# Expert-phase slot buffers moved into the freed key rows, late modulation moved to the Vector engine, tail loads and stores split over two DMA queues, and step schedule retuned

A Trainium2 kernel in raw Bass, reviewed for correctness before it was run.

## The reference

~~~python
import numpy as np
import jax
import jax.numpy as jnp
def _softmax(x, axis=-1):
    return jax.nn.softmax(x, axis=axis)
def _gelu(x):
    return jax.nn.gelu(x, approximate=True)
def _silu(x):
    return jax.nn.silu(x)
def _sigmoid(x):
    return jax.nn.sigmoid(x)
def _layernorm(x, axis=-1, eps=1e-05):
    m = jnp.mean(x, axis=axis, keepdims=True)
    v = jnp.var(x, axis=axis, keepdims=True)
    return (x - m) / jnp.sqrt(v + eps)
def _scatter_add(tgt, idx, src, axis=0):
    return tgt.at[idx].add(src)
def _segment_sum(src, seg, n):
    return jax.ops.segment_sum(src, seg, n)
kernel_name = 'mk_adaln_d1_jaxref_r8_9ca452'
def setup_inputs(seed: int=0):
    np.random.seed(seed)
    _w = jnp.asarray
    def _L0_attn_setup():
        import jax, jax.numpy as jnp
        import numpy as np
        B, T, C, H = (2, 256, 128, 16)
        D_K = C // H
        key = jax.random.key(seed)
        kx, kq, kk, kv, ko = jax.random.split(key, 5)
        std_qkv = (2.0 / (C + H * D_K)) ** 0.5
        std_o = (2.0 / (H * D_K + C)) ** 0.5
        return {'x': jax.random.normal(kx, (B, T, C), dtype=jnp.float32), 'Q': jax.random.normal(kq, (C, H, D_K), dtype=jnp.float32) * std_qkv, 'K': jax.random.normal(kk, (C, H, D_K), dtype=jnp.float32) * std_qkv, 'V': jax.random.normal(kv, (C, H, D_K), dtype=jnp.float32) * std_qkv, 'O': jax.random.normal(ko, (H * D_K, C), dtype=jnp.float32) * std_o}
    _L0_attn_in = _L0_attn_setup()
    def _L0_ffn_setup():
        import jax, jax.numpy as jnp
        import numpy as np
        E = 8
        K = 2
        CAP_FACTOR = 1.0
        key = jax.random.key(seed)
        ks = jax.random.split(key, 5)
        B, T, C, H = (4, 256, 128, 512)
        x = jax.random.normal(ks[0], (B, T, C), dtype=jnp.float32)
        Wr = jax.random.normal(ks[1], (C, E), dtype=jnp.float32) * 0.02
        br = jnp.zeros((E,), jnp.float32)
        W1 = jax.random.normal(ks[2], (E, C, H), dtype=jnp.float32) * 0.02
        b1 = jnp.zeros((E, H), jnp.float32)
        W2 = jax.random.normal(ks[3], (E, H, C), dtype=jnp.float32) * 0.02
        b2 = jnp.zeros((E, C), jnp.float32)
        return {'x': x, 'Wr': Wr, 'br': br, 'W1': W1, 'b1': b1, 'W2': W2, 'b2': b2}
    _L0_ffn_in = _L0_ffn_setup()
    _L0_c = _w((lambda *s: np.random.randn(*s).astype(np.float32) * 0.05)(8, 128))
    _L0_wmod = _w((lambda *s: np.random.randn(*s).astype(np.float32) * 0.05)(128, 6 * 128) * 128 ** (-0.5))
    _d = {'L0_attn_x': _L0_attn_in['x'], 'L0_attn_Q': _L0_attn_in['Q'], 'L0_attn_K': _L0_attn_in['K'], 'L0_attn_V': _L0_attn_in['V'], 'L0_attn_O': _L0_attn_in['O'], 'L0_ffn_Wr': _L0_ffn_in['Wr'], 'L0_ffn_br': _L0_ffn_in['br'], 'L0_ffn_W1': _L0_ffn_in['W1'], 'L0_ffn_b1': _L0_ffn_in['b1'], 'L0_ffn_W2': _L0_ffn_in['W2'], 'L0_ffn_b2': _L0_ffn_in['b2'], 'L0_c': _L0_c, 'L0_wmod': _L0_wmod}
    _x0 = _d['L0_attn_x']
    _d['L0_attn_x'] = jax.random.normal(jax.random.fold_in(jax.random.key(seed), 1), (8, 512, 128), dtype=_x0.dtype)
    del _x0
    return _d
def reference(L0_attn_x, L0_attn_Q, L0_attn_K, L0_attn_V, L0_attn_O, L0_ffn_Wr, L0_ffn_br, L0_ffn_W1, L0_ffn_b1, L0_ffn_W2, L0_ffn_b2, L0_c, L0_wmod):
    def _L0_attn_ref(x, Q, K, V, O):
        import jax, jax.numpy as jnp
        import numpy as np
        B, T, C, H = (2, 256, 128, 16)
        D_K = C // H
        d_k = Q.shape[-1]
        q = jnp.einsum('btc,chd->bhtd', x, Q)
        k = jnp.einsum('btc,chd->bhtd', x, K)
        v = jnp.einsum('btc,chd->bhtd', x, V)
        w = jnp.einsum('bhtd,bhzd->bhtz', q, k) * d_k ** 0.5
        t = w.shape[-1]
        mask = jnp.tril(jnp.ones((t, t), dtype=bool))
        w = jnp.where(mask, w, -jnp.inf)
        w = jax.nn.softmax(w, axis=-1)
        o = jnp.einsum('bhtz,bhzd->bhtd', w, v)
        b, h, tt, dk = o.shape
        o = jnp.transpose(o, (0, 2, 1, 3)).reshape(b, tt, h * dk)
        return jnp.einsum('bti,ic->btc', o, O)
    def _L0_ffn_ref(x, Wr, br, W1, b1, W2, b2):
        import jax, jax.numpy as jnp
        import numpy as np
        E = 8
        K = 2
        CAP_FACTOR = 1.0
        B, T, C = x.shape
        N = B * T
        xf = x.reshape(N, C)
        logits = xf @ Wr + br
        topv, topi = jax.lax.top_k(logits, K)
        gates = jax.nn.softmax(topv, axis=-1)
        rw = jnp.zeros((N, E), xf.dtype).at[jnp.arange(N)[:, None], topi].set(gates)
        cap = int(N * K / E * CAP_FACTOR)
        sel = jax.nn.one_hot(topi, E, dtype=jnp.int32).sum(1)
        rank = jnp.cumsum(sel, axis=0) - sel
        keep = (sel > 0) & (rank < cap)
        tok = jnp.broadcast_to(jnp.arange(N, dtype=jnp.int32)[:, None], (N, E))
        eid = jnp.broadcast_to(jnp.arange(E, dtype=jnp.int32)[None, :], (N, E))
        rank_c = jnp.where(keep, rank, cap)
        buf = jnp.full((E, cap), N, dtype=jnp.int32)
        buf = buf.at[eid, rank_c].set(tok, mode='drop')
        xpad = jnp.concatenate([xf, jnp.zeros((1, C), xf.dtype)], axis=0)
        xg = xpad[buf]
        h = jax.nn.gelu(jnp.einsum('ecd,edh->ech', xg, W1) + b1[:, None, :], approximate=False)
        out = jnp.einsum('ech,ehd->ecd', h, W2) + b2[:, None, :]
        rw_pad = jnp.concatenate([rw, jnp.zeros((1, E), rw.dtype)], axis=0)
        w = rw_pad[buf, jnp.arange(E, dtype=jnp.int32)[:, None]]
        weighted = out * w[..., None]
        final = jnp.zeros((N + 1, C), xf.dtype).at[buf.reshape(-1)].add(weighted.reshape(-1, C))
        return final[:N].reshape(B, T, C)
    x = L0_attn_x
    mod = (_silu(L0_c) @ L0_wmod).reshape(L0_c.shape[0], 6, 1, -1)
    sa, ca, ga, sb, cb, gb = (mod[:, 0], mod[:, 1], mod[:, 2], mod[:, 3], mod[:, 4], mod[:, 5])
    ga = (2 * (ga >= 0) - 1) * jnp.maximum(jnp.abs(ga), 0.25)
    gb = (2 * (gb >= 0) - 1) * jnp.maximum(jnp.abs(gb), 0.25)
    h = _layernorm(x, axis=-1) * (1 + ca) + sa
    x = x + ga * _L0_attn_ref(h, L0_attn_Q, L0_attn_K, L0_attn_V, L0_attn_O)
    h = _layernorm(x, axis=-1) * (1 + cb) + sb
    x = x + gb * _L0_ffn_ref(h, L0_ffn_Wr, L0_ffn_br, L0_ffn_W1, L0_ffn_b1, L0_ffn_W2, L0_ffn_b2)
    return x
_drawn_inputs = setup_inputs
def setup_inputs(seed=0):
    import zlib
    import numpy as np
    out = dict(_drawn_inputs(seed))
    spreads = {'L0_ffn_br': (0.0, 0.498), 'L0_ffn_b1': (0.0, 0.8), 'L0_ffn_b2': (0.0, 0.588)}
    factors = {'L0_ffn_Wr': 4.224, 'L0_ffn_W1': 7.452, 'L0_ffn_W2': 6.787}
    for name, (base, spread) in spreads.items():
        noise = np.random.default_rng([zlib.crc32(name.encode()), seed]).standard_normal(out[name].shape)
        drawn = base * np.exp(spread * noise) if base else spread * noise
        out[name] = jnp.asarray(drawn.astype(out[name].dtype))
    for name, factor in factors.items():
        out[name] = (out[name] * factor).astype(out[name].dtype)
    return out
~~~

## The kernel before

This version passed the check below.

Parts that the change does not touch are left out, as marked.

~~~python
from contextlib import ExitStack
from itertools import count
import concourse.bass as bass
from concourse import mybir
F32 = mybir.dt.float32
BF16 = mybir.dt.bfloat16
U32 = mybir.dt.uint32
ALU = mybir.AluOpType
ACT = mybir.ActivationFunctionType
AX = mybir.AxisListType
P = 128
B, T, C, H = 8, 512, 128, 16
D = C // H
NT = T // P
N = B * T
E = 8
FF = 512
NF = FF // P
CAP = N * 2 // E
ROW = 2 * C + 2
MOD, H2, GATE, DEST = slice(0, C), slice(C, 2 * C), 2 * C, 2 * C + 1
FAR = 1.0e6
NEG = -3.0e38
NEG_EXP = -1.0e30
EPS = 1e-5
SCALE = float(D) ** 0.5
HALVES = 2
HH = H // HALVES
ORDER = [0, 2, 4, 6, 1, 3, 5, 7]
PARTS = 3
QROWS = PARTS * D
SROWS = PARTS * QROWS
MROW = SROWS
LROWS = SROWS + PARTS
LOADS = 16 * 2 * PARTS
KPARTS = 2 * PARTS - 1
LOWS = 7
TILES = [(e, 0) for e in range(LOWS)] + [(e, 1) for e in range(LOWS)] + [(e, k) for e in range(LOWS, E) for k in range(2)]
LOAD_OF = [sum(TILES[i][0] != TILES[i - 1][0] for i in range(1, t + 1)) for t in range(2 * E)]
UNITS = ([(0, p, 1) for p in range(8)] + [(1, p, 1) for p in range(8)]
         + [(2, p, 2) for p in range(0, 8, 2)] + [(3, p, 4) for p in range(0, 8, 4)])
UH = len(UNITS)
UB = HALVES * UH
GROUPS = [range(0, 4), range(4, 8), range(8, 12), range(12, 16), range(16, 20), range(20, 22)]
GB = HALVES * len(GROUPS)
SRING = 3
TRING = 3
PRING = UH // 2
FILLS = 32
ZEROS = 8
SLOTS = 5
PAUSE_FROM = 5
FILL_AT = [UB + 44 + 3 * i for i in range(FILLS)] + [UB + 154 + 13 * i for i in range(ZEROS)]
def width(kind):
    return T - P * kind
def group_of(u):
    return [n for n, g in enumerate(GROUPS) if u in g][0]
def ring(s, n):
    return s % n if s < UB - UB % n else s - (UB - UB % n)
def ring_before(s, n):
    for back in range(1, UB):
        if ring((s - back) % UB, n) == ring(s, n):
            return (1, s - back + UB) if s < back else (0, s - back)
SCORE, SHIFT = UB, 88
OUT = SHIFT + UB
ROUTE = OUT + UB
LAST = ROUTE + 56
# ... lines 68 to 73 left out
PV_AT = [SHIFT + g for g in (8, 12, 13, 23, 23, 25, 27, 34, 34, 44, 45, 46)]
AT = {
# ... lines 76 to 79 left out
    "m1": SHIFT + 6, "m1_copy": SHIFT + 5, "mrow1": SHIFT + 7, "gate_wo": SHIFT + 24, "o0": SHIFT + 26,
    "o0_T": SHIFT + 31, "on0": [SHIFT + 33, SHIFT + 34, SHIFT + 34], "o1": OUT + 3, "o1_T": OUT + 8,
    "on1": [OUT + 7, OUT + 8, OUT + 8], "o_T": OUT + 13, "oT": OUT + 13, "proj": OUT + 25, "x1": OUT + 25,
    "gb": OUT + 10, "stat2": OUT + 26, "mean2": OUT + 26, "dev2": OUT + 28, "norm2": OUT + 35, "h2a": OUT + 44,
    "h2b": OUT + 45, "row_b": OUT + 40, "h2_T": OUT + 40, "h2": OUT + 39, "logit": OUT + 42, "gexp": ROUTE + 6,
    "rank": ROUTE + 11, "ids": ROUTE + 9, "qstore": 12, "kstore": 14,
}
R_LOG = 42
R_TOP1, R_LOG2, R_TOP2, R_GAP = (42, 42, 43, 43, 44), 45, (47, 47, 48, 48, 49), 50
R_SEL, R_SWAP, R_IDS, R_DEN, R_ONE, R_TWO, R_RANK = 51, 50, 54, 53, 54, 63, 54
SCATTER_AT = [ROUTE + g for g in (17, 21, 34, 34, 37, 47, 48, 52)]
SOON = {"norm2": 11, "h2a": 18, "h2b": 18, "row_b": 18, "h2_T": 18, "h2": 17, "logit": 15, "gexp": 16,
    "rank": 21, "ids": 17, "oT": 1, "proj": 12, "x1": 11, "stat2": 12, "mean2": 9, "dev2": 12, "o_T": 1}
ROUTE_SOON = 14
SCATTER6_AT = [ROUTE + g for g in (-2, -1, 1, 5, 8, 8, 9, 9)]
SCATTER5_AT = [ROUTE + g for g in (16, 20, 21, 23, 24, 26, 28, 30)]
FIRST_TILES = 6
SLOT_T_AT = [28, 31, 43, 45, 67, 72, 73]
UP_AT = [31, 40, 46, 70, 70, 74]
DOWN_AT = [44, 62, 68, 72, 85]
TABLE_AT = 31
GELU_AT = [32, 45, 51, 67, 67, 75]
COPY_AT = [24, 32, 45, 50, 68, 71, 75]
FINISH_AT = [66, 66, 68, 78, 78]
SEND_AT = [92, 98, 98, 98]
SLOT_IN_AT = 6
LAST_GB = 6
WARM_AT = []
M_USES = {
    "m1": ("m_copied", 2, 2), "o1_T": ("o_norm", 4, 4), "rank": ("r_carry", 1, 1), "o_T": ("oT_copied", 1, 1),
    "h1_T": ("h1_ready", 1, 1), "q": ("qr", 1, 1), "k": ("kr", 1, 1), "proj": ("x1_done", 1, 1),
    "v": ("v_copied", 1, 1), "o0_T": ("o_norm", 4, 2), "m0": ("m_copied", 2, 1), "h2_T": ("h2T_copied", 1, 1),
    "logit": ("r_log", 1, 1),
}
EARLY, EARLY2 = 29, 4
CLEAR, ROWS_OUT, MODULATE, REST = 47, 84, 26, 50
AHEAD = ("stat1", "mean1", "dev1", "norm1", "h1_T", "h1", "q", "q1", "qr", "q2", "q3", "k", "k1", "kr", "k2", "k3",
         "qstore", "kstore", "load0")
FIRST = {"v": 28, "v_copy": 28, "load1": AT["load0"] + 1}
def place(name, b):
    if b == 0 and name in FIRST:
        return FIRST[name]
    return AT[name] + UB * b - ((0, EARLY, EARLY2)[b] if b < 3 and name in AHEAD else 0)        - (SOON.get(name, 0) if b == B - 2 else 0) + (LAST_GB if name == "gb" and b == B - 1 else 0)
def at(n, name):
    for b in range(B):
        if place(name, b) == n:
            return b
    return None
def route_step(n, b):
    return n - OUT - UB * b + (ROUTE_SOON if b == B - 2 else 0)
def scatter_place(b, z):
    return (SCATTER6_AT if b == B - 2 else SCATTER5_AT if b == B - 3 else SCATTER_AT)[z] + UB * b
# ... lines 132 to 138 left out
def adaln_moe_kernel(nc, x, wq, wk, wv, wo, wr, br, w1, b1, w2, b2, cT, wmod, out):
    ctx = ExitStack()
    with ctx:
        def sb(name, shape, dt=F32):
            return ctx.enter_context(nc.sbuf_tensor(name, shape, dt))
        def sem(name):
            return ctx.enter_context(nc.semaphore(name))
        modd = nc.dram_tensor("mod_dram", [B, 4 * C], F32).ap()
        qd = nc.dram_tensor("q_dram", [2, PARTS, P, T], BF16).ap()
        kd = nc.dram_tensor("k_dram", [2, KPARTS, P, T], BF16).ap()
        slots = nc.dram_tensor("slots_dram", [E * CAP, ROW], F32).ap()
        picks = nc.dram_tensor("picks_dram", [2 * N, C], F32).ap()
        xall = sb("xall", [P, B, NT, C])
        modB = sb("modB", [P, B, 4 * C])
        qrows = sb("qrows", [P, 2, H, T], BF16)
        krows = sb("krows", [P, 2, H, T], BF16)
        prob = sb("prob", [P, PRING, T])
        vpad = sb("vpad", [P, 2, NT, H, 32])
        wq_sb = sb("wq_sb", [P, C])
        wk_sb = sb("wk_sb", [P, C])
        wv_sb = sb("wv_sb", [P, C])
        wo_sb = sb("wo_sb", [P, C])
# ... lines 161 to 237 left out
        myslot = sb("myslot", [P, 2, NT])
        over = sb("over", [P, 2, NT])
        index = sb("index", [P, 2, 2, NT], U32)
        qf = qrows[:, :, :, :].rearrange("p a h t -> p (a h t)").bitcast(F32)
        kf = krows[:, :, :, :].rearrange("p a h t -> p (a h t)").bitcast(F32)
        hid = qf[:, 0:2 * NF * T].rearrange("p (a k t) -> p a k t", a=2, k=NF)
        slotT = qf[:, 4096:4096 + 2 * T].rearrange("p (a t) -> p a t", a=2)
        ysum = qf[:, 5120:5120 + T].rearrange("p (j c) -> p j c", j=NT)
        yout = qf[:, 5632:5632 + 4 * T].rearrange("p (a j c) -> p a j c", a=4, j=NT)
        two = kf.rearrange("p (b k j c) -> p b k j c", b=B, k=2, j=NT)
        slotin = prob[:, :, :].rearrange("p a t -> p (a t)")[:, 0:SLOTS * NT * ROW]\
            .rearrange("p (a j c) -> p a j c", a=SLOTS, j=NT)
        dest = sb("dest", [P, 8, NT], U32)
        ps = ctx.enter_context(nc.psum_tensor("ps", [P, 8, T], F32))
        SB_, TB, OB, M = 0, SRING, SRING + TRING, SRING + TRING + 1
        mb = ps[:, M, :].bitcast(BF16)
        names = """maskrow_set x0_in x1_in x_in wqkv_in wo_in mod_w_in route_w_in b_in prefilled zeroed mod_stored modB_in
        c_exp c_set modT_mm modrow_mm mod_T mod_row mod_sgn mod_abs mod_max mod_out
        consts ident0 ones_set ones_in vpad_set
        s1_bn s1_var s1_v s1_rstd s1_norm s1_tr h1_ready
        q_mm k_mm v_mm v_copied q1 q2 q3 qr k1 k2 k3 kr v_placed
        q_stored k_stored half0_loaded0 half0_loaded1 half1_loaded0 half1_loaded1
        scored maxed n1 nr n2 n3 m_tr m_copied mrow0_in mrow1_in
        shifted expd masked pved o_copied o_tr o_rec o_norm oT_tr oT_copied proj_mm wo_ga x1_done
        s2_bn s2_var s2_v s2_rstd s2_norm h2_a h2_b rows_b0 rows_b1 h2T_tr h2T_copied logit_mm
        r_log r_top1 r_eq1 r_pick1 r_best1 r_swap r_hot1 r_log2 r_top2 r_eq2 r_pick2 r_best2 r_hot2 r_sel
        g_gap g_exp g_den g_one g_two id_set rank_mm r_rank r_carry r_prod r_myrank r_myslot
        r_ahead r_over r_index scattered0 scattered1 id_next
        w_in0 w_in1 w_in2 w_in3 slot_in0 slot_in1 slot_in2 slot_in3 slot_in4 slot_tr slot_T hid_mm hid_done y_mm y_add y_done dest_done
        picked0 picked1 picked2 picked3 gb_in0 gb_in1 paused x2_low x2 out_done""".split()
        S = {n: sem(n) for n in names}
        two_in = [sem(f"two_in{b}") for b in range(0, B, 2)]
        low_in = [sem(f"low_in{b}") for b in range(0, B, 4)]
        block = ctx.enter_context(nc.Block())
        def earlier(b, back=1):
            return b >= back
        def down_bank(n, j):
            return (5, 6, 7, 4)[j] if n == 2 * E - 1 else 4 + n % 2
        @block.sync
        def _(sp):
            sp.dma_start(xall[:, 0], x[0].rearrange("(j p) c -> p j c", p=P)).then_inc(S["x0_in"], 16)
            sp.dma_start(wq_sb[:, :], wq).then_inc(S["wqkv_in"], 16)
            sp.dma_start(wk_sb[:, :], wk).then_inc(S["wqkv_in"], 16)
            sp.dma_start(wv_sb[:, :], wv).then_inc(S["wqkv_in"], 16)
            sp.dma_start(xall[:, 1], x[1].rearrange("(j p) c -> p j c", p=P)).then_inc(S["x1_in"], 16)
            sp.wait_ge(S["ones_set"], 1)
            for z in range(2):
                sp.dma_start(krows[MROW:LROWS, z].rearrange("p h (n m) -> p (h n) m", m=P),
                             onesb[0:PARTS, None, :].to_broadcast([PARTS, H * NT, P])).then_inc(S["ones_in"], 16)
            def load_rest():
                sp.dma_start(xall[:, 2:B], x[2:B].rearrange("b (j p) c -> p b j c", p=P)).then_inc(S["x_in"], 16)
                sp.dma_start(wo_sb[:, :], wo).then_inc(S["wo_in"], 16)
                sp.dma_start(wr_sb[:, :], wr).then_inc(S["route_w_in"], 16)
# ... lines 291 to 296 left out
            def load_modulation():
                sp.wait_ge(S["mod_stored"], 16)
                sp.dma_start(modB[:, :, :], modd.partition_broadcast(P)).then_inc(S["modB_in"], 16)
            def store_queries(b):
                if earlier(b, 2):
# ... lines 302 to 333 left out
            def load_gb(b):
                if earlier(b, 2):
                    sp.wait_ge(S[f"scattered{b % 2}"], 16 * 2 * NT * (b // 2))
                else:
                    sp.wait_ge(S["modB_in"], 16)
# ... lines 339 to 341 left out
            def copy_row(b):
                sp.wait_ge(S["h2_b"], b + 1)
                if earlier(b, 2):
                    sp.wait_ge(S[f"scattered{b % 2}"], 16 * 2 * NT * (b // 2))
                sp.dma_start(rows[:, b % 2, 1, :, H2], rows[:, b % 2, 0, :, H2]).then_inc(S[f"rows_b{b % 2}"], 16)
            def load_slots(t):
                e, k = TILES[t]
                if t >= SLOTS:
                    sp.wait_ge(S["y_done"], NT * (t - SLOTS + 1))
                    sp.wait_ge(S["dest_done"], t - SLOTS + 1)
                sp.wait_ge(S["scattered0"], 16 * 2 * NT * (B // 2))
                sp.wait_ge(S["scattered1"], 16 * 2 * NT * (B // 2 - 1 + k))
                sp.dma_start(slotin[:, t % SLOTS], slots[e * CAP + k * T:e * CAP + (k + 1) * T, :]
                             .rearrange("(j p) c -> p j c", p=P)).then_inc(S[f"slot_in{t % SLOTS}"], 16)
            def load_expert(i):
                t = LOAD_OF.index(i)
                if i >= 4:
                    sp.wait_ge(S["y_mm"], LOAD_OF.index(i - 3))
                e = TILES[t][0]
                sp.dma_start(w1_sb[:, i % 4], w1[e]).then_inc(S[f"w_in{i % 4}"], 16)
                sp.dma_start(w2_sb[:, i % 4], w2[e].rearrange("(k p) c -> p k c", p=P)).then_inc(S[f"w_in{i % 4}"], 16)
            def step(n):
# ... lines 364 to 376 left out
                if b is not None:
                    if earlier(b, 2):
                        sp.wait_ge(S["shifted"], UB * (b - 2) + UH)
                    load_rows(b, 0)
                b = at(n, "mrow0")
# ... lines 382 to 387 left out
                if b is not None:
                    if earlier(b, 2):
                        sp.wait_ge(S["shifted"], UB * (b - 2) + UB)
                    load_rows(b, 1)
                if n == AT["load0"] + 2:
                    store_modulation()
                if n == REST:
                    load_rest()
                if n == ROWS_OUT:
                    load_modulation()
                if n == SHIFT + UB * (B - 1) + 6:
                    sp.wait_ge(S["pved"], GB * (B - 1))
                    load_expert(0)
                    load_expert(1)
                if n == SHIFT + UB * B + SLOT_IN_AT:
                    sp.wait_ge(S["o_copied"], 2 * B)
                    for t in range(SLOTS):
                        load_slots(t)
                        if 2 <= t < 4:
                            load_expert(t)
            for n in range(UB * (B - 1) + LAST):
                step(n)
            for t in range(4, 2 * E):
                if LOAD_OF[t] != LOAD_OF[t - 1]:
                    load_expert(LOAD_OF[t])
                if t >= SLOTS:
                    load_slots(t)
            pv = picks.rearrange("(k b p j) c -> b k p j c", k=2, b=B, p=P)
            for k, tiles in ((0, 2 * E - 2), (1, 2 * E)):
                for z in range(4):
                    sp.wait_ge(S[f"picked{z}"], 16 * NT * ((tiles + 3 - z) // 4))
                for b in range(B):
                    sp.dma_start(two[:, b, k], pv[b, k]).then_inc(two_in[b // 2] if k else low_in[b // 4], 16)
            for b in range(B):
                sp.wait_ge(S["x2"], b + 1)
                sp.dma_start(out[b].rearrange("(j p) c -> p j c", p=P), xall[:, b]).then_inc(S["out_done"], 16)
            sp.wait_ge(S["out_done"], 16 * B)
        @block.tensor
        def _(pe):
            mm = nc.tensor.matmul
            def idle_products(n, bank):
                for _ in range(n):
                    mm(ps[:, bank, :], onesb[:, :], onesb[:, None, :].to_broadcast([P, T // P, P]), start=True, stop=True)
            pe.wait_ge(S["ones_set"], 1)
# ... lines 432 to 475 left out
            def score(b, s):
# ... lines 477 to 482 left out
                if not back or earlier(b):
                    pe.wait_ge(S["maxed"], UB * (b - back) + before + 1)
                bank = ps[:, SB_ + ring(s, SRING), :]
                for i in range(nh):
# ... lines 487 to 489 left out
                if nh == 1:
                    last.then_inc(S["scored"], 1)
                    return
                diag = bank[:, 0:nh * w].rearrange("p (n w) -> p n w", n=nh)[:, :, qb * P:w]
                mm(diag, identb[:, :], mask[:, 0:nh, :], start=False, stop=True,
                   skip_group_check=True).then_inc(S["scored"], 1)
            def shifted(b, s):
                half, (kind, pos, nh) = s // UH, UNITS[s % UH]
                w = width(kind)
                if s % UH == 0:
                    pe.wait_ge(S[f"mrow{half}_in"], 48 * (b + 1))
                    if not earlier(b):
                        pe.wait_ge(S["ones_in"], 32)
                back, before = ring_before(s, TRING)
                if not back or earlier(b):
                    pe.wait_ge(S["expd"], UB * (b - back) + before + 1)
                bank = ps[:, TB + ring(s, TRING), :]
                for i in range(nh):
                    h = half * HH + pos + i
                    last = mm(bank[:, i * w:(i + 1) * w], krows[0:LROWS, b % 2, h, kind * P:(kind + 1) * P],
                              qrows[0:LROWS, b % 2, h, kind * P:T], start=(i == 0 or b < B - 1),
                              stop=(b < B - 1), skip_group_check=True)
                if b == B - 1:
                    if s == 0:
                        pe.wait_ge(S["consts"], 10)
                    diag = bank[:, 0:nh * w].rearrange("p (n w) -> p n w", n=nh)[:, :, 0:P]
                    last = mm(diag, identb[:, :], late[:, None, :].to_broadcast([P, nh, P]), start=False, stop=True,
                              skip_group_check=True)
                last.then_inc(S["shifted"], 1)
            def values(b, half, g):
                if g == 0:
# ... lines 521 to 524 left out
                    if half or earlier(b):
                        pe.wait_ge(S["o_copied"], 2 * b + half)
                pe.wait_ge(S["expd" if b == B - 1 else "masked"], UB * b + UH * half + GROUPS[g][-1] + 1)
                for v in GROUPS[g]:
                    kind, pos, nh = UNITS[v]
# ... lines 530 to 605 left out
            def down(n):
# ... lines 607 to 609 left out
                for j in range(NT):
# ... lines 611 to 613 left out
                    if n == 2 * E - 1 or j == NT - 1:
                        last.then_inc(S["y_mm"], 1)
            def step(n):
                b = at(n, "m1")
# ... lines 618 to 658 left out
                if b is not None:
                    h2_T(b)
                b = at(n, "logit")
                if b is not None:
                    logits(b)
                b, s = unit(n, SCORE)
                if b is not None:
                    score(b, s)
                    if n < SHIFT:
                        idle_products(1, TB)
                b, s = unit(n, SHIFT)
                if b is not None:
                    shifted(b, s)
                for z, g in enumerate(PV_AT):
                    b = due(n, g)
                    if b is not None:
                        values(b, z // len(GROUPS), z % len(GROUPS))
                x = n - SHIFT - UB * B
                for g, count in WARM_AT:
                    if x == g:
                        pe.wait_ge(S["expd"], UB * B)
                        idle_products(count, 4)
                for t, g in enumerate(SLOT_T_AT):
# ... lines 682 to 691 left out
            for t in range(FIRST_TILES - 1, 2 * E):
# ... lines 693 to 696 left out
                if t == 2 * E - 1:
                    up(t)
                    pe.wait_ge(S["slot_T"], 2 * E)
                    pe.wait_ge(S["y_add"], 2 * E - 1)
                    pe.wait_ge(S["r_carry"], B)
                down(t)
        @block.scalar
        def _(act):
# ... lines 705 to 715 left out
            def first_part(b, z, part):
                act.wait_ge(S[z + "_mm"], b + 1)
                if earlier(b):
                    act.wait_ge(S[z + "_stored"], 16 * (PARTS if z == "q" else KPARTS) * b)
                fn(part[:, 0, :], ps[:, M, :], ACT.Copy).then_inc(S[z + "1"], 1)
            def second_part(b, z, z32, part):
# ... lines 722 to 844 left out
                    act.wait_ge(S["c_set"], 3)
                    fn(csig[:, 0:1], csig[:, 0:1], ACT.Gelu)
                for t, g in enumerate(GELU_AT):
                    if x == g:
                        gelu(t)
            for n in range(UB * (B - 1) + LAST):
                step(n)
            for t in range(FIRST_TILES, 2 * E):
                gelu(t)
        @block.vector
        def _(dve):
            tt, ts, red = nc.vector.tensor_tensor, nc.vector.tensor_scalar, nc.vector.tensor_reduce
            stt, cp = nc.vector.scalar_tensor_tensor, nc.vector.tensor_copy
            def modulation_columns():
                dve.wait_ge(S["c_exp"], 1)
                ts(csig[:, :], csig[:, :], 1.0, None, ALU.add).then_inc(S["c_set"], 1)
                dve.wait_ge(S["c_set"], 1)
                nc.vector.reciprocal(csig[:, :], csig[:, :]).then_inc(S["c_set"], 1)
                dve.wait_ge(S["c_set"], 2)
                dve.wait_ge(S["mod_w_in"], 32)
                tt(csilu[:, :], csig[:, :], cT_sb[:, :], ALU.mult).then_inc(S["c_set"], 1)
                dve.wait_ge(S["modT_mm"], 1)
                cp(saT[:, :], ps[:, M, 0:B]).then_inc(S["mod_T"], 1)
                ts(caT[:, :], ps[:, M, B:2 * B], 1.0, None, ALU.add).then_inc(S["mod_T"], 1)
                cp(sbT[:, :], ps[:, M, 2 * B:3 * B]).then_inc(S["mod_T"], 1)
                ts(cbT[:, :], ps[:, M, 3 * B:4 * B], 1.0, None, ALU.add).then_inc(S["mod_T"], 1)
                nc.vector.memset(carry[:, :], 0.0).then_inc(S["mod_T"], 1)
                dve.wait_ge(S["mod_T"], 5)
                dve.wait_ge(S["consts"], 8)
            def modulation_rows():
                dve.wait_ge(S["mod_row"], 1)
                ts(msgn, mrow, 0.0, 2.0, ALU.is_ge, ALU.mult).then_inc(S["mod_sgn"], 1)
                dve.wait_ge(S["mod_sgn"], 1)
                ts(msgn, msgn, 1.0, None, ALU.subtract).then_inc(S["mod_sgn"], 1)
                dve.wait_ge(S["mod_sgn"], 2)
                for n, (a, z) in enumerate(((0, C), (3 * C, 4 * C))):
                    tt(mrow[:, a:z], mrow[:, a:z], msgn[:, a:z], ALU.mult).then_inc(S["mod_abs"], 1)
                    dve.wait_ge(S["mod_abs"], n + 1)
                    ts(mrow[:, a:z], mrow[:, a:z], 0.25, None, ALU.max).then_inc(S["mod_max"], 1)
                    dve.wait_ge(S["mod_max"], n + 1)
                    tt(mrow[:, a:z], mrow[:, a:z], msgn[:, a:z], ALU.mult).then_inc(S["mod_out"], 1)
                ts(mrow[:, 2 * C:3 * C], mrow[:, 2 * C:3 * C], 1.0, None, ALU.add).then_inc(S["mod_out"], 1)
            def statistics(x_, z, stat):
                for j in range(NT):
# ... lines 889 to 904 left out
            def normalised(b, z, l_, x_, mv, rstd):
                dve.wait_ge(S[f"s{z}_rstd"], b + 1)
                if earlier(b):
                    dve.wait_ge(S["s1_tr" if z == 1 else "h2T_tr"], b)
                    if z == 2:
                        dve.wait_ge(S["h2_a"], b)
                for j in range(NT):
                    ts(l_[:, j, :], x_[:, j, :], mv[:, j, 0:1], rstd[:, j:j + 1], ALU.subtract, ALU.mult)\
                        .then_inc(S[f"s{z}_norm"], 1)
            def rest(b, z, z32, part):
                dve.wait_ge(S[z + "1"], b + 1)
                if earlier(b):
                    dve.wait_ge(S[z + "3"], b)
                tt(z32[:, :], ps[:, M, :], part[:, 0, :], ALU.subtract).then_inc(S[z + "r"], 1)
            def maximum(b, s):
                half, (kind, pos, nh) = s // UH, UNITS[s % UH]
                w = width(kind)
                dve.wait_ge(S["scored"], UB * b + s + 1)
                if s % UH == 0 and earlier(b):
                    dve.wait_ge(S["nr"], 2 * b + half - 1)
                if nh == 1:
                    if not earlier(b) and s == 0:
                        dve.wait_ge(S["maskrow_set"], 2)
                    nc.vector.tensor_tensor_reduce(
                        ps[:, SB_ + ring(s, SRING), 0:w], ps[:, SB_ + ring(s, SRING), 0:w], maskrow[:, T - w:T], -1.0, -NEG,
                        ALU.add, ALU.min, negmax[:, half, NT - 1 - kind, pos:pos + 1]).then_inc(S["maxed"], 1)
                    return
                red(negmax[:, half, NT - 1 - kind, pos:pos + nh],
                    ps[:, SB_ + ring(s, SRING), 0:nh * w].rearrange("p (n w) -> p n w", n=nh),
                    AX.X, ALU.max, negate=True).then_inc(S["maxed"], 1)
            def split_maxima(b, half, n):
                z = 2 * b + half
                def part(i):
                    return mparts[:, half, :, i, :]
                if n == 0:
                    dve.wait_ge(S["maxed"], UB * b + UH * (half + 1))
                    if earlier(b):
                        dve.wait_ge(S["m_tr"], z - 1)
# ... lines 943 to 983 left out
            def route(b, s):
# ... lines 985 to 1087 left out
                if s == R_RANK + 3:
# ... lines 1089 to 1094 left out
                    else:
                        dve.wait_ge(S["r_ahead"], 3)
                        tt(myslot[:, :, :], top_slot[:, :, :], myrank[:, :, :], ALU.subtract)\
                            .then_inc(S["r_myslot"], 1)
                    ts(over[:, :, :], myrank[:, :, :], float(CAP), FAR, ALU.is_ge, ALU.mult).then_inc(S["r_over"], 1)
                if s == R_RANK + 4:
                    dve.wait_ge(S["r_over"], b + 1)
                    dve.wait_ge(S["r_myslot"], b + 1)
                    if earlier(b, 2):
                        dve.wait_ge(S[f"scattered{b % 2}"], 16 * 2 * NT * (b // 2))
                    first = E * CAP + (CAP - 1 if b == B - 1 else 0)
                    stt(index[:, u], over[:, :, :], float(first), myslot[:, :, :], ALU.add, ALU.add)\
                        .then_inc(S["r_index"], 1)
            def slots_copy(n):
                dve.wait_ge(S["slot_tr"], n + 1)
                if n >= 2:
                    dve.wait_ge(S["hid_mm"], NF * (n - 1))
                cp(slotT[:, n % 2, :], ps[:, 6, :]).then_inc(S["slot_T"], 1)
                if n >= 8:
                    dve.wait_ge(S[f"picked{n % 4}"], 16 * NT * (n // 4 - 1))
                cp(dest[:, n % 8, :], slotin[:, n % SLOTS, :, DEST]).then_inc(S["dest_done"], 1)
            def add_bias(n):
                dve.wait_ge(S["y_mm"], n + 1)
                if not earlier(n):
                    dve.wait_ge(S["b_in"], 32)
                if n:
                    dve.wait_ge(S["y_done"], NT * n)
                tt(ysum, ps[:, 4 + n % 2, :].rearrange("p (j c) -> p j c", j=NT),
                   b2_sb[:, TILES[n][0]:TILES[n][0] + 1, :].to_broadcast([P, NT, C]), ALU.add).then_inc(S["y_add"], 1)
                dve.wait_ge(S["y_add"], n + 1)
            def add_bias_of(n, j):
                dve.wait_ge(S["y_mm"], n + j + 1)
                if j == 0:
                    dve.wait_ge(S["y_done"], NT * n)
                tt(ysum[:, j], ps[:, down_bank(n, j), j * P:(j + 1) * P], b2_sb[:, TILES[n][0]], ALU.add)\
                    .then_inc(S["y_add"], 1)
                dve.wait_ge(S["y_add"], n + j + 1)
            def gated(n, j):
                stt(yout[:, n % 4, j], ysum[:, j], slotin[:, n % SLOTS, j, GATE:GATE + 1], slotin[:, n % SLOTS, j, MOD],
                    ALU.mult, ALU.mult).then_inc(S["y_done"], 1)
            def finish(n):
                if n == 2 * E - 1:
                    dve.wait_ge(S[f"picked{n % 4}"], 16 * NT * (n // 4))
                    for j in range(NT):
                        add_bias_of(n, j)
# ... lines 1140 to 1142 left out
                if n >= 4:
                    dve.wait_ge(S[f"picked{n % 4}"], 16 * NT * (n // 4))
                for j in range(NT):
                    gated(n, j)
            def add(b, k):
                if k:
                    dve.wait_ge(two_in[b // 2], 32)
                    dve.wait_ge(S["x2_low"], b + 1)
                elif b % 4 == 0:
                    dve.wait_ge(low_in[b // 4], 16 * 4)
                tt(xall[:, b], xall[:, b], two[:, b, k], ALU.add).then_inc(S["x2" if k else "x2_low"], 1)
            def step(n):
                if n == 2:
                    modulation_columns()
                if n == MODULATE:
                    modulation_rows()
                for k in range(4):
                    b = due(n, AT["n1"][k])
                    if b is not None:
                        split_maxima(b, 1, k)
# ... lines 1163 to 1190 left out
                b = at(n, "stat2")
                if b is not None:
                    second_statistics(b)
                b = at(n, "mean2")
                if b is not None:
                    mean_and_variance(b, 2, l2b, l2m)
                b = at(n, "norm2")
                if b is not None:
                    normalised(b, 2, l2, xall[:, b], l2m, l2r)
                for k in range(3):
                    b = due(n, AT["on0"][k])
                    if b is not None:
                        normalise(b, 0, k)
                b, s = unit(n, SCORE)
                if b is not None:
                    maximum(b, s)
                x = n - SHIFT - UB * B
                for t, g in enumerate(COPY_AT):
                    if x == g:
# ... lines 1210 to 1223 left out
        def _(pool):
# ... lines 1225 to 1294 left out
            def causal(b, s):
                kind, pos, nh = UNITS[s % UH]
                w = width(kind)
                pool.wait_ge(S["expd"], UB * b + s + 1)
                blk = prob[:, s % PRING, 0:nh * w].rearrange("p (n w) -> p n w", n=nh)[:, :, 0:P]
                sel_(out=blk, in_=blk, compare_op=ALU.is_ge, fill=0.0, base=0,
                     pattern=[[0, nh], [1, P]], channel_multiplier=-1).then_inc(S["masked"], 1)
            def h2_scale(b):
                pool.wait_ge(S["s2_norm"], NT * (b + 1))
                if earlier(b):
                    pool.wait_ge(S["h2_b"], b)
                tt(h2[:, :, :], l2[:, :, :], modB[:, b:b + 1, 2 * C:3 * C].to_broadcast([P, NT, C]),
                   ALU.mult).then_inc(S["h2_a"], 1)
            def h2_add(b):
                pool.wait_ge(S["h2_a"], b + 1)
                if earlier(b, 2):
                    pool.wait_ge(S[f"scattered{b % 2}"], 16 * 2 * NT * (b // 2))
                    pool.wait_ge(S[f"rows_b{b % 2}"], 16 * (b // 2))
                tt(rows[:, b % 2, 0, :, H2], h2[:, :, :],
                   modB[:, b:b + 1, C:2 * C].to_broadcast([P, NT, C]), ALU.add).then_inc(S["h2_b"], 1)
            def next_ids(b):
                pool.wait_ge(S["id_set"], 2 * (b + 1))
                ts(tokid[:, :, :], tokid[:, :, :], float(T), None, ALU.add).then_inc(S["id_next"], 1)
            pauses = count(1)
            def pause():
                z = next(pauses)
                if z > 1:
                    pool.wait_ge(S["paused"], z - 1)
                ms(spare[:, :], 0.0).then_inc(S["paused"], 1)
            def scatter(b, n):
                u, (k, j) = b % 2, divmod(n, NT)
                if n == 0:
# ... lines 1327 to 1330 left out
                    pool.wait_ge(S[f"gb_in{b % 2}"], 16 * (b // 2 + 1))
                    pool.wait_ge(S["h2_b"], b + 1)
                if n == NT:
                    pool.wait_ge(S[f"rows_b{b % 2}"], 16 * (b // 2 + 1))
                pool.indirect_dma_start(slots, bass.IndirectOffsetOnAxis(index[:, u, k, j:j + 1], 0),
                                        rows[:, u, k, j, :], None, bounds_check=E * CAP - 1,
                                        oob_is_err=False).then_inc(S[f"scattered{b % 2}"], 16)
                if b >= PAUSE_FROM:
                    pause()
            def send(n):
                if not earlier(n):
                    pool.wait_ge(S["zeroed"], 16 * ZEROS)
                pool.wait_ge(S["dest_done"], n + 1)
                for j in range(NT):
                    pool.wait_ge(S["y_done"], NT * n + j + 1)
                    pool.indirect_dma_start(picks, bass.IndirectOffsetOnAxis(dest[:, n % 8, j:j + 1], 0),
                                            yout[:, n % 4, j, :], None, bounds_check=2 * N - 1,
                                            oob_is_err=False).then_inc(S[f"picked{n % 4}"], 16)
                    pause()
            def step(n):
                if n == CLEAR:
                    clear_values()
                    last_mask()
                b = at(n, "place")
                if b is not None:
                    place_values(b)
                b = at(n, "gate_wo")
                if b is not None:
# ... lines 1359 to 1363 left out
                if b is not None:
                    third_part(b, "q", q32, qpart)
                b = at(n, "k3")
                if b is not None:
                    third_part(b, "k", k32, kpart)
                b = at(n, "dev2")
                if b is not None:
                    deviation(b, 2, l2m, l2v, l2r)
                b = at(n, "h2a")
                if b is not None:
                    h2_scale(b)
                b = at(n, "h2b")
                if b is not None:
                    h2_add(b)
                b = at(n, "ids")
                if b is not None:
                    next_ids(b)
                b, s = unit(n, SHIFT)
                if b is not None and b < B - 1:
                    causal(b, s)
                for b in range(B):
                    for z in range(2 * NT):
# ... lines 1386 to 1395 left out
def kernel(L0_attn_x, L0_attn_Q, L0_attn_K, L0_attn_V, L0_attn_O, L0_ffn_Wr, L0_ffn_br, L0_ffn_W1,
# ... lines 1397 to 1420 left out
    aps = [nc.dram_tensor(n, a.shape, mybir.dt.from_np(a.dtype), kind="ExternalInput").ap()
           for n, a in arrays.items()]
    out = nc.dram_tensor("out_0", (B, T, C), F32, kind="ExternalOutput").ap()
# ... lines 1424 to 1427 left out
~~~

## The change

The change shortens the hand-over from attention to the expert phase and the kernel's tail. The slot ring grows from five to seven tiles and moves from `prob` to the key-row buffer, so the first tiles can load once batch 6 has finished with its half. The last two batches' `h2` scale and shift run on the Vector engine instead of Pool, and half of the final `picks` loads and output stores go out on the ScalarE queue. Several step positions, idle products and Pool pauses are retuned to match.

~~~diff
--- before.py
+++ after.py
@@ -47,10 +47,11 @@
 TRING = 3
 PRING = UH // 2
 FILLS = 32
 ZEROS = 8
-SLOTS = 5
+SLOTS = 7
 PAUSE_FROM = 5
+PAUSE_TO = 10
 FILL_AT = [UB + 44 + 3 * i for i in range(FILLS)] + [UB + 154 + 13 * i for i in range(ZEROS)]
 def width(kind):
     return T - P * kind
 def group_of(u):
@@ -85,26 +86,26 @@
     "rank": ROUTE + 11, "ids": ROUTE + 9, "qstore": 12, "kstore": 14,
 }
 R_LOG = 42
 R_TOP1, R_LOG2, R_TOP2, R_GAP = (42, 42, 43, 43, 44), 45, (47, 47, 48, 48, 49), 50
-R_SEL, R_SWAP, R_IDS, R_DEN, R_ONE, R_TWO, R_RANK = 51, 50, 54, 53, 54, 63, 54
+R_SEL, R_SWAP, R_IDS, R_DEN, R_ONE, R_TWO, R_RANK = 51, 50, 54, 53, 54, 58, 54
 SCATTER_AT = [ROUTE + g for g in (17, 21, 34, 34, 37, 47, 48, 52)]
-SOON = {"norm2": 11, "h2a": 18, "h2b": 18, "row_b": 18, "h2_T": 18, "h2": 17, "logit": 15, "gexp": 16,
-    "rank": 21, "ids": 17, "oT": 1, "proj": 12, "x1": 11, "stat2": 12, "mean2": 9, "dev2": 12, "o_T": 1}
+SOON = {"norm2": 11, "h2a": 19, "h2b": 18, "row_b": 19, "h2_T": 18, "h2": 17, "logit": 15, "gexp": 16,
+    "rank": 21, "ids": 9, "oT": 1, "proj": 12, "x1": 11, "stat2": 11, "mean2": 9, "dev2": 12, "o_T": 1}
 ROUTE_SOON = 14
-SCATTER6_AT = [ROUTE + g for g in (-2, -1, 1, 5, 8, 8, 9, 9)]
-SCATTER5_AT = [ROUTE + g for g in (16, 20, 21, 23, 24, 26, 28, 30)]
+SCATTER6_AT = [ROUTE + g for g in (2, 3, 6, 10, 13, 13, 14, 15)]
+SCATTER5_AT = [ROUTE + g for g in (14, 15, 15, 16, 18, 20, 22, 26)]
 FIRST_TILES = 6
-SLOT_T_AT = [28, 31, 43, 45, 67, 72, 73]
-UP_AT = [31, 40, 46, 70, 70, 74]
-DOWN_AT = [44, 62, 68, 72, 85]
-TABLE_AT = 31
-GELU_AT = [32, 45, 51, 67, 67, 75]
-COPY_AT = [24, 32, 45, 50, 68, 71, 75]
+SLOT_T_AT = [43, 45, 57, 58, 67, 72, 73]
+UP_AT = [44, 56, 58, 70, 70, 74]
+DOWN_AT = [57, 64, 67, 72, 85]
+TABLE_AT = 45
+GELU_AT = [45, 51, 54, 78, 78, 78]
+COPY_AT = [43, 52, 60, 61, 68, 71, 75]
 FINISH_AT = [66, 66, 68, 78, 78]
-SEND_AT = [92, 98, 98, 98]
+SEND_AT = [97, 97, 97, 97]
 SLOT_IN_AT = 6
-LAST_GB = 6
+LAST_GB = -4
 WARM_AT = []
 M_USES = {
     "m1": ("m_copied", 2, 2), "o1_T": ("o_norm", 4, 4), "rank": ("r_carry", 1, 1), "o_T": ("oT_copied", 1, 1),
     "h1_T": ("h1_ready", 1, 1), "q": ("qr", 1, 1), "k": ("kr", 1, 1), "proj": ("x1_done", 1, 1),
@@ -118,9 +119,10 @@
 FIRST = {"v": 28, "v_copy": 28, "load1": AT["load0"] + 1}
 def place(name, b):
     if b == 0 and name in FIRST:
         return FIRST[name]
-    return AT[name] + UB * b - ((0, EARLY, EARLY2)[b] if b < 3 and name in AHEAD else 0)        - (SOON.get(name, 0) if b == B - 2 else 0) + (LAST_GB if name == "gb" and b == B - 1 else 0)
+    return AT[name] + UB * b - ((0, EARLY, EARLY2)[b] if b < 3 and name in AHEAD else 0) \
+        - (SOON.get(name, 0) if b == B - 2 else 0) + (LAST_GB if name == "gb" and b == B - 1 else 0)
 def at(n, name):
     for b in range(B):
         if place(name, b) == n:
             return b
@@ -147,8 +149,9 @@
         qd = nc.dram_tensor("q_dram", [2, PARTS, P, T], BF16).ap()
         kd = nc.dram_tensor("k_dram", [2, KPARTS, P, T], BF16).ap()
         slots = nc.dram_tensor("slots_dram", [E * CAP, ROW], F32).ap()
         picks = nc.dram_tensor("picks_dram", [2 * N, C], F32).ap()
+        pv = picks.rearrange("(k b p j) c -> b k p j c", k=2, b=B, p=P)
         xall = sb("xall", [P, B, NT, C])
         modB = sb("modB", [P, B, 4 * C])
         qrows = sb("qrows", [P, 2, H, T], BF16)
         krows = sb("krows", [P, 2, H, T], BF16)
@@ -243,11 +246,11 @@
         hid = qf[:, 0:2 * NF * T].rearrange("p (a k t) -> p a k t", a=2, k=NF)
         slotT = qf[:, 4096:4096 + 2 * T].rearrange("p (a t) -> p a t", a=2)
         ysum = qf[:, 5120:5120 + T].rearrange("p (j c) -> p j c", j=NT)
         yout = qf[:, 5632:5632 + 4 * T].rearrange("p (a j c) -> p a j c", a=4, j=NT)
-        two = kf.rearrange("p (b k j c) -> p b k j c", b=B, k=2, j=NT)
-        slotin = prob[:, :, :].rearrange("p a t -> p (a t)")[:, 0:SLOTS * NT * ROW]\
-            .rearrange("p (a j c) -> p a j c", a=SLOTS, j=NT)
+        slotin = kf[:, 0:SLOTS * NT * ROW].rearrange("p (a j c) -> p a j c", a=SLOTS, j=NT)
+        two_low = prob[:, 0:B].rearrange("p b (j c) -> p b j c", j=NT)
+        two = kf[:, 0:B * T].rearrange("p (b j c) -> p b j c", b=B, j=NT)
         dest = sb("dest", [P, 8, NT], U32)
         ps = ctx.enter_context(nc.psum_tensor("ps", [P, 8, T], F32))
         SB_, TB, OB, M = 0, SRING, SRING + TRING, SRING + TRING + 1
         mb = ps[:, M, :].bitcast(BF16)
@@ -262,9 +265,9 @@
         s2_bn s2_var s2_v s2_rstd s2_norm h2_a h2_b rows_b0 rows_b1 h2T_tr h2T_copied logit_mm
         r_log r_top1 r_eq1 r_pick1 r_best1 r_swap r_hot1 r_log2 r_top2 r_eq2 r_pick2 r_best2 r_hot2 r_sel
         g_gap g_exp g_den g_one g_two id_set rank_mm r_rank r_carry r_prod r_myrank r_myslot
         r_ahead r_over r_index scattered0 scattered1 id_next
-        w_in0 w_in1 w_in2 w_in3 slot_in0 slot_in1 slot_in2 slot_in3 slot_in4 slot_tr slot_T hid_mm hid_done y_mm y_add y_done dest_done
+        w_in0 w_in1 w_in2 w_in3 slot_in0 slot_in1 slot_in2 slot_in3 slot_in4 slot_in5 slot_in6 slot_tr slot_T hid_mm hid_done y_mm y_add y_done dest_done
         picked0 picked1 picked2 picked3 gb_in0 gb_in1 paused x2_low x2 out_done""".split()
         S = {n: sem(n) for n in names}
         two_in = [sem(f"two_in{b}") for b in range(0, B, 2)]
         low_in = [sem(f"low_in{b}") for b in range(0, B, 4)]
@@ -348,8 +351,11 @@
                 e, k = TILES[t]
                 if t >= SLOTS:
                     sp.wait_ge(S["y_done"], NT * (t - SLOTS + 1))
                     sp.wait_ge(S["dest_done"], t - SLOTS + 1)
+                else:
+                    sp.wait_ge(S["maxed"], UB * (B if t >= 3 else B - 1))
+                    sp.wait_ge(S["shifted"], UB * (B if t >= 3 else B - 1))
                 sp.wait_ge(S["scattered0"], 16 * 2 * NT * (B // 2))
                 sp.wait_ge(S["scattered1"], 16 * 2 * NT * (B // 2 - 1 + k))
                 sp.dma_start(slotin[:, t % SLOTS], slots[e * CAP + k * T:e * CAP + (k + 1) * T, :]
                              .rearrange("(j p) c -> p j c", p=P)).then_inc(S[f"slot_in{t % SLOTS}"], 16)
@@ -399,27 +405,33 @@
                     sp.wait_ge(S["pved"], GB * (B - 1))
                     load_expert(0)
                     load_expert(1)
                 if n == SHIFT + UB * B + SLOT_IN_AT:
+                    for t in range(3):
+                        load_slots(t)
                     sp.wait_ge(S["o_copied"], 2 * B)
-                    for t in range(SLOTS):
+                    load_expert(2)
+                    load_slots(3)
+                    load_expert(3)
+                if n == place("row_b", B - 1) + 1:
+                    for t in range(4, FIRST_TILES):
                         load_slots(t)
-                        if 2 <= t < 4:
-                            load_expert(t)
             for n in range(UB * (B - 1) + LAST):
                 step(n)
             for t in range(4, 2 * E):
                 if LOAD_OF[t] != LOAD_OF[t - 1]:
                     load_expert(LOAD_OF[t])
-                if t >= SLOTS:
+                if t >= FIRST_TILES:
                     load_slots(t)
-            pv = picks.rearrange("(k b p j) c -> b k p j c", k=2, b=B, p=P)
-            for k, tiles in ((0, 2 * E - 2), (1, 2 * E)):
-                for z in range(4):
-                    sp.wait_ge(S[f"picked{z}"], 16 * NT * ((tiles + 3 - z) // 4))
-                for b in range(B):
-                    sp.dma_start(two[:, b, k], pv[b, k]).then_inc(two_in[b // 2] if k else low_in[b // 4], 16)
+            for z in range(4):
+                sp.wait_ge(S[f"picked{z}"], 16 * NT * ((2 * E - 2 + 3 - z) // 4))
             for b in range(B):
+                sp.dma_start(two_low[:, b], pv[b, 0]).then_inc(low_in[b // 4], 16)
+            for z in range(4):
+                sp.wait_ge(S[f"picked{z}"], 16 * NT * ((2 * E + 3 - z) // 4))
+            for b in range(0, B, 2):
+                sp.dma_start(two[:, b], pv[b, 1]).then_inc(two_in[b // 2], 16)
+            for b in range(0, B, 2):
                 sp.wait_ge(S["x2"], b + 1)
                 sp.dma_start(out[b].rearrange("(j p) c -> p j c", p=P), xall[:, b]).then_inc(S["out_done"], 16)
             sp.wait_ge(S["out_done"], 16 * B)
         @block.tensor
@@ -495,15 +507,17 @@
                    skip_group_check=True).then_inc(S["scored"], 1)
             def shifted(b, s):
                 half, (kind, pos, nh) = s // UH, UNITS[s % UH]
                 w = width(kind)
+                back, before = ring_before(s, TRING)
+                if not back or earlier(b):
+                    pe.wait_ge(S["expd"], UB * (b - back) + before + 1)
                 if s % UH == 0:
+                    if s == 0 and 1 <= b <= 3:
+                        idle_products(4, TB + ring(s, TRING))
                     pe.wait_ge(S[f"mrow{half}_in"], 48 * (b + 1))
                     if not earlier(b):
                         pe.wait_ge(S["ones_in"], 32)
-                back, before = ring_before(s, TRING)
-                if not back or earlier(b):
-                    pe.wait_ge(S["expd"], UB * (b - back) + before + 1)
                 bank = ps[:, TB + ring(s, TRING), :]
                 for i in range(nh):
                     h = half * HH + pos + i
                     last = mm(bank[:, i * w:(i + 1) * w], krows[0:LROWS, b % 2, h, kind * P:(kind + 1) * P],
@@ -664,9 +678,9 @@
                 b, s = unit(n, SCORE)
                 if b is not None:
                     score(b, s)
                     if n < SHIFT:
-                        idle_products(1, TB)
+                        idle_products(4 if s >= UB - 2 else 1, TB)
                 b, s = unit(n, SHIFT)
                 if b is not None:
                     shifted(b, s)
                 for z, g in enumerate(PV_AT):
@@ -850,8 +864,15 @@
             for n in range(UB * (B - 1) + LAST):
                 step(n)
             for t in range(FIRST_TILES, 2 * E):
                 gelu(t)
+            for z in range(4):
+                act.wait_ge(S[f"picked{z}"], 16 * NT * ((2 * E + 3 - z) // 4))
+            for b in range(1, B, 2):
+                act.dma_start(two[:, b], pv[b, 1]).then_inc(two_in[b // 2], 16)
+            for b in range(1, B, 2):
+                act.wait_ge(S["x2"], b + 1)
+                act.dma_start(out[b].rearrange("(j p) c -> p j c", p=P), xall[:, b]).then_inc(S["out_done"], 16)
         @block.vector
         def _(dve):
             tt, ts, red = nc.vector.tensor_tensor, nc.vector.tensor_scalar, nc.vector.tensor_reduce
             stt, cp = nc.vector.scalar_tensor_tensor, nc.vector.tensor_copy
@@ -910,8 +931,19 @@
                         dve.wait_ge(S["h2_a"], b)
                 for j in range(NT):
                     ts(l_[:, j, :], x_[:, j, :], mv[:, j, 0:1], rstd[:, j:j + 1], ALU.subtract, ALU.mult)\
                         .then_inc(S[f"s{z}_norm"], 1)
+            def late_scale(b):
+                dve.wait_ge(S["s2_norm"], NT * (b + 1))
+                dve.wait_ge(S["h2_b"], b)
+                tt(h2[:, :, :], l2[:, :, :], modB[:, b:b + 1, 2 * C:3 * C].to_broadcast([P, NT, C]),
+                   ALU.mult).then_inc(S["h2_a"], 1)
+            def late_add(b):
+                dve.wait_ge(S["h2_a"], b + 1)
+                dve.wait_ge(S[f"scattered{b % 2}"], 16 * 2 * NT * (b // 2))
+                dve.wait_ge(S[f"rows_b{b % 2}"], 16 * (b // 2))
+                tt(rows[:, b % 2, 0, :, H2], h2[:, :, :],
+                   modB[:, b:b + 1, C:2 * C].to_broadcast([P, NT, C]), ALU.add).then_inc(S["h2_b"], 1)
             def rest(b, z, z32, part):
                 dve.wait_ge(S[z + "1"], b + 1)
                 if earlier(b):
                     dve.wait_ge(S[z + "3"], b)
@@ -1149,9 +1181,9 @@
                     dve.wait_ge(two_in[b // 2], 32)
                     dve.wait_ge(S["x2_low"], b + 1)
                 elif b % 4 == 0:
                     dve.wait_ge(low_in[b // 4], 16 * 4)
-                tt(xall[:, b], xall[:, b], two[:, b, k], ALU.add).then_inc(S["x2" if k else "x2_low"], 1)
+                tt(xall[:, b], xall[:, b], (two if k else two_low)[:, b], ALU.add).then_inc(S["x2" if k else "x2_low"], 1)
             def step(n):
                 if n == 2:
                     modulation_columns()
                 if n == MODULATE:
@@ -1196,8 +1228,14 @@
                     mean_and_variance(b, 2, l2b, l2m)
                 b = at(n, "norm2")
                 if b is not None:
                     normalised(b, 2, l2, xall[:, b], l2m, l2r)
+                b = at(n, "h2a")
+                if b is not None and b >= B - 2:
+                    late_scale(b)
+                b = at(n, "h2b")
+                if b is not None and b >= B - 2:
+                    late_add(b)
                 for k in range(3):
                     b = due(n, AT["on0"][k])
                     if b is not None:
                         normalise(b, 0, k)
@@ -1345,9 +1383,10 @@
                     pool.wait_ge(S["y_done"], NT * n + j + 1)
                     pool.indirect_dma_start(picks, bass.IndirectOffsetOnAxis(dest[:, n % 8, j:j + 1], 0),
                                             yout[:, n % 4, j, :], None, bounds_check=2 * N - 1,
                                             oob_is_err=False).then_inc(S[f"picked{n % 4}"], 16)
-                    pause()
+                    if n < PAUSE_TO:
+                        pause()
             def step(n):
                 if n == CLEAR:
                     clear_values()
                     last_mask()
@@ -1369,12 +1408,12 @@
                 b = at(n, "dev2")
                 if b is not None:
                     deviation(b, 2, l2m, l2v, l2r)
                 b = at(n, "h2a")
-                if b is not None:
+                if b is not None and b < B - 2:
                     h2_scale(b)
                 b = at(n, "h2b")
-                if b is not None:
+                if b is not None and b < B - 2:
                     h2_add(b)
                 b = at(n, "ids")
                 if b is not None:
                     next_ids(b)
~~~

## The check

The check is the build for the chip, then a run in the instruction-level simulator with its race detector on. The run must end, and the outputs must be finite and agree with the reference within bounds. The ways it can end:

A. it passes
B. a data race: two accesses to the same memory (SBUF, PSUM or DRAM) that nothing orders, a PSUM bank conflict among them
C. a semaphore race: a wait that different increments can meet, or an increment or clear that is not ordered with a wait and can change what the wait sees
D. deadlock or hang: instructions wait on each other for ever, whether the build finds the cycle, the simulator stops, or the run times out
E. NaN or inf turns up in an output or on the way
F. wrong values: finite, but they differ from the reference by more than the check allows
G. a read of memory that was never written or still holds another tile's data, or an access out of bounds
H. the build refuses the kernel: no space, an operand or instruction that the hardware rules do not allow, or a check of the builder such as low-precision accumulation
I. the chip stops the program with an error

## The review, before the run

**`slotin` over `krows` (highest risk).**
- Each tile takes 4·258 = 1032 words. Seven take 7224 of the 8192 in `kf`.
- Parity 0 of `krows` is words 0–4095 and parity 1 is 4096–8191. Tiles 0–2 end at 3096, inside batch 6's half. Tile 3 spans 3096–4128 and crosses into batch 7's half.
- The guard matches this split: `UB * (B if t >= 3 else B - 1)` on both `maxed` and `shifted`. `maxed` implies `scored`, so both PE readers are covered, and through them the earlier row loads.
- For `t >= SLOTS`, `y_done >= NT*(t-6)` and `dest_done >= t-6` cover tile t-7.

**The dropped `o_copied` guard for tiles 0–2.** `slot_in0` used to imply that attention had ended.
- PE writes bank 6 (the attention output bank) at x=43. Program order puts `o1_T` of batch 7 at x=8, and that step must already have waited for the copied output it transposes.
- `slotT` overlays batch 7's query rows. `slots_copy` waits for `slot_tr`, which PE issues after every batch 7 `shifted` matmul.

**`two_low` and `two`.**
- `two_low` uses 8 of `prob`'s 11 rows, and SP has passed `o_copied >= 16`.
- `two` covers words 0–4095, which are slots 0–3. Both queues first wait for 256 on every `picked`, so every `gated` has read its tile.
- `two_in` receives 16 from SP and 16 from ScalarE against a wait of 32. `out_done` receives 8·16 = 128.

**`late_scale` and `late_add`.**
- `h2_a` and `h2_b` now have two incrementing engines. The first Vector increment follows `wait_ge(h2_b, 6)`, which needs all six Pool adds and so all six Pool scales. No wait can be met by the wrong increment.
- `h2`, `l2` and `rows` reuse is guarded by `h2_b`, `h2_a`, `scattered` and `rows_b`, with the same counts as before.
- `modB` reaches Vector through the Pool chain behind `h2_b`.
- Pool skips exactly the batches that Vector takes.

**Deadlock.**
- SP at n=446 issues `load_gb(7)` and then waits for `scattered0 >= 512`. Batch 6's scatters sit at 442–455 on Pool. They need SP only up to `copy_row(6)` at 417 and Vector up to 440.
- `copy_row(7)` at 480 waits for Vector at 485. Vector at 483 waits for PE's first slot transpose, which needs only the load issued at 446.
- PE `slot_T(3)` at x=58 waits for copy 2 at Vector x=60, and that needs PE only up to x=57.
- `gelu(1)` at ScalarE x=51 waits for `up(1)` at x=56. The last `gexp` at x=50 is already past.
- `up(4)` at PE x=70 waits for `gelu(3)` at ScalarE x=78, and nothing earlier on ScalarE needs a later PE step.
- `slot_T(6)` at x=73 needs `load_expert(6)`, which needs `y_mm >= 3`; `down(2)` is at 67.
- `finish(4)` at 78 waits for `send(0)` at Pool x=97. Batch 7's scatters before it need Vector only up to x=58.

**`R_TWO` from 63 to 58.** The gate's own guard is not shown. `R_ONE` and `R_IDS` at 54 already write the same `rows` buffer, so the wait for the earlier scatter should precede both positions. This is the place that deserves the least trust.

**Idle products.** `ring_before(0, 3)` gives unit 42 of the previous batch, whose bank is also 3. The `expd` wait now comes before the dummy matmuls. The following matmul starts with `start=True`, so the bank is overwritten.

**DRAM.** The last batch fills slots downward from `CAP-1` with at most 512 rows per expert. Low tiles (rows 0–511) never meet it, so loading them during its scatters is safe, as before.

**Fewer pauses.** Buffer reuse rests on `picked`, `y_done` and `dest_done`, not on `paused`.

**Also checked.** There are about 156 semaphores. No SBUF is added. The fp32 arithmetic is unchanged.

Chances: A 86%, B 5%, C 2%, D 4%, E 0.5%, F 1%, G 0.5%, H 0.5%, I 0.5%.

Forecast: A

## The result

The version passed the check. It also gave the right result on a Trainium2 chip.

## Which parts matter

Each of these was run through the same check:

- the change without its part at lines 352 to 422 (from `sp.wait_ge(S["scattered0"], 16 * 2 * NT * (B // 2))`) of the kernel before: was refused by the build ("AssertionError: in_.size() = 65536, out.size() = 16384 in_.shape = (128, 4, 128), out.shape = (128, 128) /   line 1454, in kernel: adaln_moe_kernel(nc, *aps, out) /   line 279, in adaln_moe_kernel: @block.sync")
- the change without its part at lines 499 to 668 (from `if s % UH == 0:`) of the kernel before: passed the check

## Why

The version passed the check and gave the right result on a Trainium2 chip. What follows is why the riskiest places hold. The orderings come from the printed lines and from counting; where code is left out, such as PE's slot transpose and ScalarE's exponentials, they are inferred from the semaphore names. The named slips are not run.

**Slots 0–2 over key rows still near use.** A tile is 4·258 = 1032 words. Each parity half of `krows` is 4096 words of `kf`, so tiles 0–2 end at word 3095, inside the half of the even batches. Tile 3 covers 3096–4127 and crosses into the half that batch 7 uses. The added waits split at the same point: `sp.wait_ge(S["maxed"], UB * (B if t >= 3 else B - 1))`, and the same for `shifted`. That is 308, the end of batch 6, for tiles 0–2, and 352, the end of batch 7, for tiles 3–6. With `t >= 4` in its place, tile 3 would have lost the direct guard on words 4096–4127, which hold batch 7's keys for head 0, and would have rested on the `o_copied` wait that SP passes before it.

**The wait cycle around `copy_row`.** In SP's order, tiles 0–3 are issued at step 446. `copy_row(7)` follows at 480, and tiles 4 and 5 at 481. In Vector's order, `slots_copy(0)` stands at 483 and `late_add(7)` at 485. SP at 480 waits for the Vector add at 485. Vector at 483 waits for PE's first slot transpose, and PE waits for tile 0, already issued at 446. The chain therefore ends. Had tile 0 also been issued at 481, SP, Vector and PE would have waited on each other.

**Two engines on `h2_a` and `h2_b`.** Before its increment, `late_scale` waits for `S["h2_b"]` at `b`. For batch 6 that is 6, which only the six Pool adds can make, and each add waits for its scale. Every Pool increment thus comes before the first Vector one, so no count is ambiguous. The conditions `b >= B - 2` and `b < B - 2` split the batches without overlap.

**`two` over slots 0–3, loaded from two queues.** Both queues first wait for 16·4·4 = 256 on each `picked`. Every send waits for `y_done` and `dest_done`, so all reads of `slotin` are over. `two_in` gets 16 from SP and 16 from ScalarE, and Vector waits for 32. The full sum needs both transfers complete, which agrees with the Trainium skill's page on DMA: only the full count shows that the data has landed. Each queue issues all its loads before its first wait on `x2`.

**Idle products in a live bank.** For `s == 0`, `ring_before` gives unit 42 of the batch before. The change moves the `expd` wait ahead of `idle_products(4, TB + ring(s, TRING))`, so ScalarE has finished with that bank. With the old order, the dummy matmuls could have written a bank that was still being read. For batches 1 to 3 the real matmuls use `start=True` and replace the dummy values.

**What the runs decide.** Without the part at lines 352 to 422 the build refused the kernel, with 65536 against 16384 elements. The old SP code indexed `two[:, b, k]`, and `two` no longer has the `k` dimension. This shows that the new layout and the new loads belong together. It does not test the guard on `maxed` and `shifted`.

Without the part at lines 499 to 668 the check also passed, so the added idle products and the moved wait are not needed for a right result. No run has the idle products with the old wait order.

Not settled: whether the guard is needed in practice, given how far SP has already come at step 446, and what orders the gate writes moved by `R_TWO`, whose code is not printed.

## On a chip

A simulator pass does not fix the real relative timing of DMA queues and engines; the Trainium skill's DMA page supports this, since engines of one transfer finish independently. This version also gave the right result on a Trainium2 chip.

## The review in hindsight

The forecast of A was right. Two steps decided it. The first laid the tile words against the parity halves: "Tile 3 spans 3096–4128 and crosses into batch 7's half", followed by the check that the guard changes its threshold at the same tile. The second put SP's steps 446 and 480 beside Vector's 483 and 485, which closed the cycle through `copy_row(7)`.

The argument on shared counters was also sound: "The first Vector increment follows `wait_ge(h2_b, 6)`".

There is one small gap. The review closed `slotT` over batch 7's query rows but did not mention `hid`, which lies over the other half of the query rows, nor `ysum` and `yout`, which lie over batch 7's half. The same reasoning covers them, because PE's `up` and `down` matmuls stand after all the `shifted` matmuls in PE's order. The doubt about `R_TWO` was stated as resting on code that is not printed, and the pass removes it only as far as this run goes.

## What to carry to other kernels

When a buffer moves onto memory that another phase is leaving, lay the two address maps side by side and check that the guard changes exactly where a tile crosses from one owner's range into the next. When a wait and a load change places in one engine's order, write out the step numbers of every engine on the chain and see that the first needed load stands before the wait. When two DMA queues share a semaphore, check that the consumer waits for the full sum of both, and that no other transfer can add to that count in place of one of theirs.
